# A change to a kernel

A Trainium2 kernel in raw Bass. Each change is traced through the code before it is run; then its result is given, and at the end why.

## The inputs

From the reference program:

~~~python
kernel_name = 'mk_decoder_preln_d2_seqx_r8_e20e03'
~~~

The reference program's inputs, by name, type and shape:

~~~text
x: float32 [64, 128, 128]
ctx_1024: float32 [64, 120, 128]
fside_BxS2_0: float32 [64, 120]
L0_attn_Wq: float32 [128, 128]
L0_attn_Wk: float32 [128, 128]
L0_attn_Wv: float32 [128, 128]
L0_attn_Wp: float32 [128, 128]
L0_attn_bp: float32 [128]
L0_xattn_Wq: float32 [128, 128]
L0_xattn_bq: float32 [128]
L0_xattn_Wk: float32 [128, 128]
L0_xattn_bk: float32 [128]
L0_xattn_Wv: float32 [128, 128]
L0_xattn_bv: float32 [128]
L0_xattn_Wo: float32 [128, 128]
L0_xattn_bo: float32 [128]
L0_ffn_Wm: float32 [128, 128]
L0_ffn_bm: float32 [128]
L0_ffn_expert_emb: float32 [16, 16]
L0_ffn_W1: float32 [16, 16, 64]
L0_ffn_b1: float32 [16, 64]
L0_ffn_W2: float32 [16, 64, 16]
L0_ffn_b2: float32 [16, 16]
L0_ffn_Wo: float32 [128, 128]
L0_ffn_bo: float32 [128]
L1_attn_wq: float32 [128, 128]
L1_attn_bq: float32 [128]
L1_attn_wk: float32 [128, 128]
L1_attn_bk: float32 [128]
L1_attn_wv: float32 [128, 128]
L1_attn_bv: float32 [128]
L1_attn_wo: float32 [128, 128]
L1_attn_bo: float32 [128]
L1_attn_rot_cos: float32 [512, 4]
L1_attn_rot_sin: float32 [512, 4]
L1_xattn_in_proj_weight: float32 [384, 128]
L1_xattn_in_proj_bias: float32 [384]
L1_xattn_out_proj_weight: float32 [128, 128]
L1_xattn_out_proj_bias: float32 [128]
L1_ffn_norm_scale: float32 [128]
L1_ffn_w_router: float32 [8, 128]
L1_ffn_w_up: float32 [8, 512, 128]
L1_ffn_w_down: float32 [8, 128, 256]
~~~

## The kernel

This version passes the check below. Parts that the changes do not touch are left out, as marked.

~~~python
import math
from contextlib import ExitStack
import concourse.bass as bass
from concourse import mybir
F32, F32R = mybir.dt.float32, mybir.dt.float32r
ACT = mybir.ActivationFunctionType
ALU = mybir.AluOpType
AX = mybir.AxisListType
BATCH, SEQ, EMB, CTX = 64, 128, 128, 120
HEADS, HD = 16, 8
G = 2
class Step:
    def __init__(self, i, off):
        self.i, self.off, self.static, self.ring = i, off, isinstance(i, int), off % 2
    def back(self, n):
        return Step(self.i, self.off - n)
    def count(self, per_step, plus):
        return self.i * (2 * per_step) + (self.off * per_step + plus)
    def half(self, per_use, uses=0):
        return self.i * per_use + (self.off // 2 + uses) * per_use
    def ds(self, n):
        return bass.ds(self.i * (2 * n) + self.off * n, n)
    def ds1(self, n, b):
        return bass.ds(self.i * (2 * n) + (self.off * n + b), 1)
def need(eng, sem, value):
    if not isinstance(value, int) or value > 0:
        eng.wait_ge(sem, value)
class Semaphores:
    def __init__(self, nc, ctx, tag):
        self.nc, self.tag, self.made = nc, tag, []
        ctx.callback(self.zero)
    def __call__(self, name):
        self.made.append(self.nc.alloc_semaphore(f"{self.tag}_{name}"))
        return self.made[-1]
    def zero(self):
        self.nc.all_engine_barrier()
        self.nc.clear_and_free_semaphores(self.made)
        self.nc.all_engine_barrier()
def raw_words(ap):
    return ap.bitcast(F32)
ALL_PHASES = ("a0", "c0", "f0", "a1", "c1", "f1")
SLOTS = 50
PLACES = {
# ... lines 44 to 53 left out
    "cross": {
# ... lines 55 to 61 left out
        "pool": {"high0": 50, "keys": 51, "values": 52, "bias": 103, "ctx": -96, "low": 5},
        "banks": [[('q', 0), ('v', 0)], [('k', 0), ('maxT', 1), ('xnT', -1)]],
    },
    "scrambled": {
# ... lines 66 to 70 left out
        "dve": {"stats": -50, "max": [51, 53, 55, 57, 60, 61, 63, 65], "group_k": 102, "y1": 204, "low": 6, "out0": 158, "group_v": 59,
                "norm": -38, "y0": 164, "v": 16, "spread": 67, "out1": 168, "vback": 69},
        "sp": {"values": 0, "key_part0": 1, "max_q": -48, "high1": 3, "key_part2": -46},
        "pool": {"key_part1": 0, "maxima": 51, "bias": 52, "low": 3, "max_k": -46, "high0": 5},
# ... lines 75 to 81 stand in the diff
    kn, qn = G * keys, G * SEQ
    scale = 1.0 if linear else 1.0 / math.sqrt(EMB if kind == "cross" else HD)
    q_blocks, k_stack, q_hi, k_blocks = stacks["q_blocks"], stacks["k_stack"], stacks["q_hi"], stacks["k_blocks"]
    steps_n = BATCH // G
    places = PLACES["cross" if cross else kind]
    PE_AT, ACT_AT, DVE_AT, SP_AT, POOL_AT, turns_of_bank = (places[n] for n in ("pe", "act", "dve", "sp", "pool", "banks"))
    bank_of = {name: n for n, turns in enumerate(turns_of_bank) for name, _ in turns}
    n_shift = 1
    ctx = ExitStack()
    with ctx:
        def sb(name, shape, dt=F32):
            return ctx.enter_context(nc.sbuf_tensor(f"{tag}_{name}", shape, dt))
        sem = Semaphores(nc, ctx, tag)
        def sem2(name):
            return [sem(f"{name}{r}") for r in range(2)]
# ... lines 97 to 117 left out
        outT, recip = sb("outT", [128, 2, 512]), sb("recip", [128, 2, HEADS])
        total_rows, total_eps = sb("total_rows", [128, 1]), sb("total_eps", [128, 1])
        attended, attendedT = sb("attended", [128, 2, EMB]), sb("attendedT", [128, 2, SEQ])
        banks = [ctx.enter_context(nc.psum_tensor(f"{tag}_bank{n}", [128, 512], F32)) for n in range(8)]
# ... lines 122 to 127 stand in the diff
        qhi_ready, qlo_ready, khi_ready, klo_ready = sem("qhi_ready"), sem("qlo_ready"), sem("khi_ready"), sem("klo_ready")
        transfers = {"stack": {"high0": 4, "high1": 4, "low": 4, "keys": 3}, "max": {"max_q": 1, "max_k": 4},
                     "key_parts": {"key_part0": 4, "key_part1": 4, "key_part2": 4}}
        if scrambled:
# ... lines 132 to 134 left out
        landed = {use: {queue: sem2(f"{use}_{n}") for n, (queue, count) in enumerate(counts.items()) if count} for use, counts in per_queue.items()}
# ... lines 136 to 138 left out
        scoresT_mm, probs_ready, values_mm = sem("scoresT_mm"), sem("probs_ready"), sem("values_mm")
        ones_made, outT_ready, out_mm, eps_made, recip_ready = sem("ones_made"), sem("outT_ready"), sem("out_mm"), sem("eps_made"), sem("recip_ready")
        attended_ready, attT_mm, attT_ready = sem("attended_ready"), sem("attT_mm"), sem("attT_ready")
        y_mm, y_added = sem("y_mm"), sem("y_added")
        if cross:
            ctx_loaded = sem2("ctx_loaded")
        if linear:
            feat_act, feat_done = sem("feat_act"), sem("feat_done")
        else:
            shift_in = sem2("shift_in")
            scores_mm, max_done, maxT_mm, maxT_ready = sem("scores_mm"), sem("max_done"), sem("maxT_mm"), sem("maxT_ready")
        if scrambled:
            max_spread_done, queries_made = sem("max_spread_done"), sem("queries_made")
            vT_ready, vback_mm, v_in = sem("vT_ready"), sem("vback_mm"), sem2("v_in")
            q_in = sem2("q_in")
            q_grouped, k_grouped, v_grouped = sem("q_grouped"), sem("k_grouped"), sem("v_grouped")
            rope_in, rope_mul, rope_add, rope_done = sem("rope_in"), sem("rope_mul"), sem("rope_add"), sem("rope_done")
# ... lines 156 to 162 left out
        def rows_of(parts, r, part, j):
            return raw_words(parts[:, r, part, 64 * j:64 * j + 64] if scrambled else parts[32 * j:32 * j + 32, r, part, :])
# ... lines 165 to 168 left out
        def live(s):
            return not s.static or 0 <= s.off < steps_n
# ... lines 171 to 173 left out
        def starts(t):
            return t.static and t.off == 0
# ... lines 176 to 198 left out
        def place_maxima(eng, s):
# ... lines 200 to 202 left out
            eng.dma_start(raw_words(q_blocks[s.ring][96:97, :, :]), raw_words(negmaxT[:, s.ring, :])).then_inc(shift_in[s.ring], 16)
        def place_high_queries(eng, s, rep):
# ... lines 205 to 207 left out
            for j in range(4):
                at = 32 * rep + 8 * j
                eng.dma_start(raw_words(q_blocks[s.ring][at:at + 8, j, :]), rows_of(q_parts, s.ring, 0, j)).then_inc(landed["stack"][eng.engine][s.ring], 16)
        def place_low_queries(eng, s):
# ... lines 212 to 214 left out
            for j in range(4):
                eng.dma_start(raw_words(q_blocks[s.ring][64 + 8 * j:72 + 8 * j, j, :]), rows_of(q_parts, s.ring, 1, j)).then_inc(landed["stack"][eng.engine][s.ring], 16)
        def place_keys(eng, s):
# ... lines 218 to 223 left out
            for rep, part in ((0, 0), (1, 1), (2, 0)):
                eng.dma_start(raw_words(k_stack[r][32 * rep:32 * rep + 32, :4 * kn]), raw_words(k_parts[:, r, part, :])).then_inc(landed["stack"][eng.engine][r], 16)
        def place_key_part(eng, s, rep):
# ... lines 227 to 230 left out
            for j in range(4):
                at = 32 * rep + 8 * j
                eng.dma_start(raw_words(k_placed[at:at + 8, s.ring, :]), rows_of(k_parts, s.ring, rep % 2, j)).then_inc(landed["key_parts"][eng.engine][s.ring], 16)
# ... lines 234 to 240 left out
        def place_max_queries(eng, s):
# ... lines 242 to 249 left out
            if scrambled:
                for j in range(4):
                    eng.dma_start(raw_words(q_placed[8 * j:8 * j + 8, r, :]), rows_of(q_parts, r, 0, j)).then_inc(q_in[r], 16)
            else:
                eng.dma_start(raw_words(q_hi[r][0:32, :]), raw_words(q_parts[:, r, 0, :])).then_inc(landed["max"][eng.engine][r], 16)
        def place_max_keys(eng, s):
# ... lines 256 to 259 left out
            for j in range(4):
                eng.dma_start(raw_words(k_blocks[s.ring][8 * j:8 * j + 8, j, :4 * kn]), rows_of(k_parts, s.ring, 0, j)).then_inc(landed["max"][eng.engine][s.ring], 16)
        def load_ctx(eng, s):
            need(eng, v_mm, s.count(1, -1))
            pass_waits(eng)
            eng.dma_start(ctxT[:, s.ring, :].rearrange("e (b s) -> e b s", b=G), dram["ctx"][s.ds(G), :, :].rearrange("b e s -> e b s")).then_inc(ctx_loaded[s.ring], 16)
        def place_stacks(eng, at, t, slot):
            if "ctx" in at and (s := due(t, slot, at["ctx"])):
# ... lines 268 to 287 left out
        with nc.Block() as block:
            @block.sync
            def _(sp):
                sp.dma_start(raw[:, 0, :] if scrambled else wq[:], dram["wq"]).then_inc(weights_in, 16)
                sp.dma_start(raw[:, 1, :] if scrambled else wk[:], dram["wk"]).then_inc(weights_in, 16)
                sp.dma_start(wv[:], dram["wv"]).then_inc(weights_in, 16)
                sp.dma_start(wo[:], dram["wo"]).then_inc(weights_in, 16)
                sp.dma_start(bo[:], dram["bo"].broadcast_to([128, EMB])).then_inc(weights_in, 16)
                if scrambled:
                    sp.dma_start(raw_b[:, 0, :], dram["bq"]).then_inc(weights_in, 16)
                    sp.dma_start(raw_b[:, 1, :], dram["bk"]).then_inc(weights_in, 16)
                    sp.dma_start(bv[:, 0:1], dram["bv"]).then_inc(weights_in, 16)
                    sp.dma_start(rot[:, 0, :], dram["cos"].broadcast_to([128, 4])).then_inc(rope_in, 16)
                    sp.dma_start(rot[:, 1, :], dram["sin"].broadcast_to([128, 4])).then_inc(rope_in, 16)
                    sp.wait_ge(rope_done, 1)
                    sp.dma_start(bq[:], rot_b[0:1, 0, :]).then_inc(rope_in, 16)
                    sp.dma_start(bk[:], rot_b[0:1, 1, :]).then_inc(rope_in, 16)
                elif not linear:
# ... lines 306 to 317 stand in the diff
                pool.wait_ge(ones_made, 2)
                pool.wait_ge(weights_in, 16 * n_weights)
                def add_bias(s):
                    pool.wait_ge(xn_done, s.count(1, 1))
                    pool.tensor_tensor(x_sb[:, s.ds(G), :], x_sb[:, s.ds(G), :],
                                       bo[:].unsqueeze(1).broadcast_to([128, G, EMB]), ALU.add).then_inc(x_biased, 1)
                def extend_values(s):
                    r = s.ring
                    pool.wait_ge(vraw_ready, s.count(1, 1))
                    need(pool, values_mm, s.back(1).count(32, 0))
                    pass_waits(pool)
                    values_in = v_ext[:keys, r, :, :, 0:HD]
                    raw_in = v_raw[:keys, r].rearrange("p b (h d) -> p b h d", h=HEADS)
                    if weighted:
                        a = const["abundance"][:keys, s.ds(G)].unsqueeze(2)
                        for b in range(G):
                            a_b = const["abundance"][:keys, s.ds1(G, b)]
                            pool.tensor_tensor(values_in[:, b], raw_in[:, b], a_b.unsqueeze(2).broadcast_to([keys, HEADS, HD]), ALU.mult)
                        pool.tensor_copy(v_ext[:keys, r, :, :, HD], a.broadcast_to([keys, G, HEADS])).then_inc(v_ready, 1)
                    else:
                        for b in range(G):
                            last = pool.tensor_copy(values_in[:, b], raw_in[:, b])
                        last.then_inc(v_ready, 1)
                def step(t):
                    for slot in range(SLOTS):
                        place_stacks(pool, POOL_AT, t, slot)
                        if s := due(t, slot, POOL_AT["bias"]):
# ... lines 345 to 350 stand in the diff
                act.preload_act_table_set("natural_log_exp_and_others")
                def rstd_of(s):
                    act.wait_ge(mv_done, s.count(1, 1))
                    act.activation(logvar[:, s.ring, :], mv[:, s.ring, :, 1], ACT.Ln, bias=const["eps_ln"][:]).then_inc(logvar_done, 1)
# ... lines 355 to 357 left out
                def take_out(s, b):
# ... lines 359 to 363 left out
                    act.activation(dst, src, ACT.Identity, bias=total_eps[:] if linear else const["zero"][:]).then_inc(outT_ready, 1)
                def features(t):
                    for w, mm in enumerate((q_mm, k_mm)):
# ... lines 367 to 371 left out
                def high_parts(t):
                    r = t.ring
                    for w, (mm, hi, parts, bias, n) in enumerate(((q_mm, qhi_ready, q_parts, bq, qn), (k_mm, khi_ready, k_parts, bk, kn))):
# ... lines 375 to 385 left out
                            wait_landed(act, "key_parts", t, 0)
                        act.activation(parts[:, r, 0, :], src, ACT.Identity, bias=const["zero"][:] if linear else bias[:]).then_inc(hi, 1)
                def take_maxima(B):
                    act.wait_ge(maxT_mm, B.count(1, 1))
# ... lines 390 to 395 stand in the diff
                def take_inputs(t):
                    r = t.ring
                    bank = misc[bank_of["xnT"]]
                    act.wait_ge(xnT_mm, t.count(1, 1))
# ... lines 400 to 445 left out
            @block.vector
            def _(dve):
                def row_block(s, b):
                    return x_sb[:, s.ds1(G, b), :].rearrange("p a e -> p (a e)")
# ... lines 450 to 478 left out
                def set_up():
                    dve.wait_ge(weights_in, 16 * n_weights)
                    if scrambled:
                        ident = const["ident"][:]
# ... lines 483 to 490 left out
                        for src, rows in ((raw, 128), (raw_b, 1)):
                            for w in range(2):
                                out = (wq, wk)[w][:] if rows == 128 else rot_b[:, w, :]
                                pair = src[:, w, :].rearrange("p (i e f) -> p e i f", e=2, f=16)
                                turned = out.rearrange("p (i e f) -> p e i f", e=2, f=16)
                                cos, sin = (rot[0:rows, n, :].unsqueeze(2).broadcast_to([rows, 4, 16]) for n in range(2))
                                for e, (p, q, op) in enumerate(((cos, sin, ALU.subtract), (sin, cos, ALU.add))):
                                    need(dve, rope_add, turns)
                                    dve.tensor_tensor(rope_tmp[0:rows, 0], pair[:, 0], p, ALU.mult).then_inc(rope_mul, 1)
                                    dve.tensor_tensor(rope_tmp[0:rows, 1], pair[:, 1], q, ALU.mult).then_inc(rope_mul, 1)
# ... lines 501 to 512 left out
                def low_parts(t):
                    r = t.ring
                    for w, (hi, lo, parts, bias, n) in enumerate(((qhi_ready, qlo_ready, q_parts, bq, qn), (khi_ready, klo_ready, k_parts, bk, kn))):
# ... lines 516 to 533 left out
                        else:
                            dve.tensor_tensor(v_raw[:keys, r], src, bv[:keys].unsqueeze(1).broadcast_to([keys, G, EMB]), ALU.add).then_inc(vraw_ready, 1)
                def group_values(B):
                    dve.wait_ge(v_in[B.ring], B.half(16 * 4, 1))
# ... lines 538 to 543 stand in the diff
                def take_values_back(B):
                    dve.wait_ge(vback_mm, B.count(1, 1))
                    need(dve, values_mm, B.back(1).count(32, 0))
                    dve.tensor_copy(v_ext[:, B.ring, :, :, 0:HD], misc[bank_of["vback"]][:, 0:G * EMB].rearrange("p (b h d) -> p b h d", b=G, h=HEADS)).then_inc(v_ready, 1)
                def maximum(B, n):
                    b, g = divmod(n, 4)
                    dve.wait_ge(scores_mm, B.count(8, n + 1))
                    if n == 0:
                        need(dve, maxT_mm, B.count(1, -1))
                    dve.tensor_reduce(out=negmax[:, B.ring, :].rearrange("p (j q) -> p j q", j=4)[:, :, g * G + b],
                                      in_=score_ps[n % 2][:, 0:4 * keys].rearrange("p (j k) -> p j k", j=4),
                                      axis=AX.X, op=ALU.max, negate=True).then_inc(max_done, 1)
                def spread_maxima(B):
                    dve.wait_ge(max_done, B.count(8, 8))
                    dve.wait_ge(queries_made, 2)
                    need(dve, maxT_mm, B.count(1, 0))
                    dve.tensor_tensor(max_spread[:], negmax[:, B.ring, :].unsqueeze(2).broadcast_to([128, 16 * G, 8]),
                                      query_r[:].unsqueeze(1).broadcast_to([128, 16 * G, 8]), ALU.mult).then_inc(max_spread_done, 1)
                def mask(C, n):
                    dve.wait_ge(scoresT_mm, C.count(8, n + 1))
                    need(dve, values_mm, C.count(32, 4 * n - 28))
# ... lines 565 to 570 stand in the diff
                        dve.tensor_tensor(total_eps[:], total_rows[:], const["eps_den"][:], ALU.mult).then_inc(eps_made, 1)
                    if starts(t):
                        set_up()
                    for slot in range(SLOTS):
# ... lines 575 to 597 left out
                            group_values(s)
                        if scrambled and (s := due(t, slot, DVE_AT["spread"])):
                            spread_maxima(s)
                        if scrambled and (s := due(t, slot, DVE_AT["group_k"])):
# ... lines 602 to 607 stand in the diff
                rows = 96 if linear else 97
                def used(name, s):
                    if name in ("q", "k") and linear:
                        return feat_act, s.count(2, 1 + (name == "k"))
# ... lines 612 to 618 left out
                def take_bank(name, s):
                    turns = turns_of_bank[bank_of[name]]
                    at = [n for n, _ in turns].index(name)
                    s = Step(s.i, s.off + turns[at][1])
                    while True:
# ... lines 624 to 627 left out
                        if s.static and s.off < 0:
# ... lines 629 to 633 left out
                def transpose_out(s, b):
                    pe.wait_ge(outT_ready, s.count(2, b + 1))
                    need(pe, y_added, s.count(2, b))
                    for g in range(4):
                        last = pe.transpose(post[:, g * 128:(g + 1) * 128], outT[:, b, g * SEQ:(g + 1) * SEQ], const["ident"][:])
                    last.then_inc(out_mm, 1)
                def transpose_attended(s, b):
                    pe.wait_ge(attended_ready, s.count(2, b + 1))
                    pe.transpose(post[:, 0:SEQ], attended[:, b, :], const["ident"][:]).then_inc(attT_mm, 1)
# ... lines 643 to 645 left out
                def transpose_maxima(B):
                    take_bank("maxT", B)
                    if scrambled:
                        pe.wait_ge(queries_made, 4)
                        pe.wait_ge(max_spread_done, B.count(1, 1))
# ... lines 651 to 655 left out
                    else:
                        pe.wait_ge(max_done, B.count(8, 8))
                        pe.transpose(misc[bank_of["maxT"]][0:16 * G, 0:SEQ], negmax[:, B.ring, :], const["ident"][:]).then_inc(maxT_mm, 1)
                def transpose_inputs(t):
# ... lines 660 to 662 left out
                    for b in range(G):
                        last = pe.transpose(misc[bank_of["xnT"]][:, b * SEQ:(b + 1) * SEQ], xn[:, r, b, :], const["ident"][:])
# ... lines 665 to 685 left out
                def transpose_values(B):
                    pe.wait_ge(v_grouped, B.count(1, 1))
                    take_bank("vback", B)
                    pass_waits(pe)
                    for b in range(G):
                        for g in range(4):
                            at = b * EMB + 32 * g
                            last = pe.transpose(misc[bank_of["vback"]][:, at:at + 32], head(v_stack[:], g, b, SEQ), const["ident"][:32, :32])
                    last.then_inc(vback_mm, 1)
                def scores(B, n):
                    b, g = divmod(n, 4)
                    if n == 0:
                        wait_landed(pe, "max", B, 1)
                        if scrambled:
                            pe.wait_ge(q_grouped, B.count(1, 1))
                    need(pe, max_done, B.count(8, n - 1))
                    pe.matmul(score_ps[n % 2][:, 0:4 * keys], head(q_hi[B.ring][:], g, b, SEQ), heads4(k_blocks[B.ring][:], g, b, keys),
                              start=True, stop=True).then_inc(scores_mm, 1)
                def scores_transposed(C, n):
# ... lines 705 to 712 left out
                    pe.matmul(scoreT_ps[n % 2][:keys, :], head(k_stack[C.ring][0:rows], g, b, keys), heads4(q_blocks[C.ring][0:rows], g, b, SEQ),
# ... lines 714 to 757 left out
class ExpertPhase:
    def __init__(self, nc, ctx, tag):
        self.nc, self.ctx, self.tag, self.steps_n = nc, ctx, tag, BATCH // GF
        self.sem = Semaphores(nc, ctx, tag)
    def sb(self, name, shape, dt=F32):
        return self.ctx.enter_context(self.nc.sbuf_tensor(f"{self.tag}_{name}", shape, dt))
    def live(self, s):
        return not s.static or 0 <= s.off < self.steps_n
# ... lines 766 to 774 left out
def experts_phase(nc, x_sb, const, ins):
    NH, NE, D, I = 8, 16, 16, 64
    PAIRS, UNITS, HID_BANKS = 32, 8, 5
    ROWS = 3 * D + 2
    with ExitStack() as ctx:
        ph = ExpertPhase(nc, ctx, "f0")
        sb, sem, live = ph.sb, ph.sem, ph.live
# ... lines 782 to 789 left out
        mv = sb("mv", [128, BATCH, 2])
        logvar, rstd = sb("logvar", [128, BATCH]), sb("rstd", [128, BATCH])
# ... lines 792 to 801 left out
        stats = spread[0][:, 0, 0:6 * BATCH].rearrange("p (b s) -> p b s", s=6)
# ... lines 803 to 805 left out
        hid_ps = ctx.enter_context(nc.psum_tensor("f0_hid", [128, HID_BANKS, TOK], F32))
        exp_ps = ctx.enter_context(nc.psum_tensor("f0_exp", [128, 2, TOK], F32))
        misc = ctx.enter_context(nc.psum_tensor("f0_misc", [128, TOK], F32))
        stack_free, spread_free = sem("stack_free"), sem("spread_free")
        stats_seen, loaded, zeroed, w1_split, prepared = sem("stats_seen"), sem("loaded"), sem("zeroed"), sem("w1_split"), sem("prepared")
        stats_done, mv_done, logvar_done, rstd_done, xn_done, x_biased = (sem(n) for n in (
            "stats_done", "mv_done", "logvar_done", "rstd_done", "xn_done", "x_biased"))
        xnT_mm, lnT_ready, h_mm, hT_ready, hhi_ready, hlo_ready = (sem(n) for n in (
            "xnT_mm", "lnT_ready", "h_mm", "hT_ready", "hhi_ready", "hlo_ready"))
        stacked = [sem(f"stacked{r}") for r in range(2)]
        logits_mm, shifted_ready, tanh_ready, den_free, den_ready, inv_ready, root_ready, squared, expd_ready, route_seq, share_ready = (sem(n) for n in (
            "logits_mm", "shifted_ready", "tanh_ready", "den_free", "den_ready", "inv_ready", "root_ready", "squared", "expd_ready", "route_seq", "share_ready"))
        sums_done, sum_ready, chosen_seq, chosen_ready, chosen_mm, wT_ready, w_stored = (sem(n) for n in (
            "sums_done", "sum_ready", "chosen_seq", "chosen_ready", "chosen_mm", "wT_ready", "w_stored"))
        spread_in = [[sem(f"spread_in{r}{half}") for half in range(2)] for r in range(2)]
        hid_mm, act_ready, exp_mm, prod_ready, comb_mm, combA_ready, comb_ready, y_mm, y_added = (sem(n) for n in (
# ... lines 822 to 831 left out
        with nc.Block() as block:
            @block.sync
            def _(sp):
                for dst, name in ((wm, "wm"), (bm, "bm"), (emb, "emb"), (w2, "w2"), (b2, "b2"), (wo, "wo"), (gather, "gather"), (w1_rows, "w1_rows")):
                    sp.dma_start(dst[:], ins[f"f0_{name}"]).then_inc(loaded, 16)
                sp.dma_start(bo[:], ins["f0_bo"].broadcast_to([128, EMB])).then_inc(loaded, 16)
                sp.dma_start(rank[:], ins["f0_rank"].broadcast_to([128, NE])).then_inc(loaded, 16)
                sp.wait_ge(zeroed, 1)
                for g in range(2):
                    for at in (0, D + 1, 2 * D + 2):
                        sp.dma_start(w1_raw[64 * g + at:64 * g + at + D, :], ins["f0_w1"]).then_inc(loaded, 16)
                    for at in (D, 2 * D + 1):
                        row = 64 * g + at
                        sp.dma_start(w1_raw[row:row + 1, :], ins["f0_b1"]).then_inc(loaded, 16)
                        for r in range(2):
                            sp.dma_start(raw_words(h_stack[r][row:row + 1, :, :]), const["ones"][0:16, :]).then_inc(loaded, 16)
                def step(t):
                    if live(t):
# ... lines 850 to 853 left out
                        for g in range(2):
                            for at, part in ((0, 0), (D + 1, 1), (2 * D + 2, 0)):
                                row = 64 * g + at
                                sp.dma_start(raw_words(h_stack[r][row:row + D, :, :]), raw_words(h_parts[64 * g:64 * g + 64, part, :])) \
# ... lines 858 to 870 left out
            def _(pool):
                pool.memset(w1_raw[:], 0.0).then_inc(zeroed, 1)
                pool.wait_ge(loaded, 16 * N_LOADS)
                pool.sem_inc(prepared, 1)
                def step(t):
                    if not live(t):
                        return
                    pool.wait_ge(hhi_ready, t.count(1, 1))
                    pool.wait_ge(hT_ready, t.count(1, 1))
                    need(pool, stacked[t.back(1).ring], t.back(1).half(96, 1) if not t.static or t.off > 0 else 0)
                    pool.tensor_tensor(h_parts[:, 1, :], hT[:], h_parts[:, 0, :], ALU.subtract).then_inc(hlo_ready, 1)
                    pool.wait_ge(xn_done, t.count(1, 1))
                    pool.tensor_tensor(x_sb[:, t.ds(GF), :], x_sb[:, t.ds(GF), :],
                                       bo[:].unsqueeze(1).broadcast_to([128, GF, EMB]), ALU.add).then_inc(x_biased, 1)
                    pool.wait_ge(tanh_ready, t.count(1, 1))
                    need(pool, inv_ready, t.count(1, 0))
                    pool.sem_inc(den_free, 1)
                    pool.tensor_scalar(den, expd[:], -1.0, 1.0, ALU.mult, ALU.add).then_inc(den_ready, 1)
                    pool.wait_ge(sum_ready, t.count(1, 1))
                    pool.wait_ge(expd_ready, t.count(1, 1))
                    need(pool, chosen_ready, t.count(1, 0))
                    pool.tensor_tensor(grp(expd[:]), grp(expd[:]), per_head(2), ALU.mult).then_inc(share_ready, 1)
                ph.run_steps(pool, step)
            @block.scalar
            def _(act):
                def rstd_of(n, tiles):
                    act.wait_ge(mv_done, n)
                    act.activation(logvar[:, tiles], mv[:, tiles, 1], ACT.Ln, bias=const["eps_ln"][:]).then_inc(logvar_done, 1)
                    act.wait_ge(logvar_done, n)
                    act.activation(rstd[:, tiles], logvar[:, tiles], ACT.Exp, scale=-0.5).then_inc(rstd_done, 1)
                act.preload_act_table_set("natural_log_exp_and_others")
                rstd_of(1, slice(0, GF))
                rstd_of(2, slice(GF, BATCH))
                act.preload_act_table(ACT.Gelu)
                def step(t):
                    M = t.back(1)
                    for n in range(PAIRS):
                        u = n // 4
                        if n == 10 and live(t):
                            act.wait_ge(shifted_ready, t.count(1, 1))
                            need(act, chosen_ready, t.count(1, 0))
                            act.activation(expd[:], shifted[:], ACT.Tanh, scale=0.125).then_inc(tanh_ready, 1)
                        if n == 14 and live(t):
                            act.wait_ge(root_ready, t.count(1, 1))
                            act.activation(expd[:], expd[:], ACT.Square).then_inc(squared, 1)
                        if n == 15 and live(t):
                            act.wait_ge(squared, t.count(1, 1))
                            act.activation(expd[:], expd[:], ACT.Square).then_inc(expd_ready, 1)
                        if live(M):
                            act.wait_ge(hid_mm, M.count(2 * PAIRS, 2 * n + 2))
                            if n % 4 == 0:
                                need(act, exp_mm, M.count(8 * UNITS, 8 * (u - 1)))
                            for k in (2 * n, 2 * n + 1):
                                act.activation(act_out[:, k % 16, :], hid_ps[:, k % HID_BANKS, :], ACT.Gelu).then_inc(act_ready, 1)
                ph.run_steps(act, step)
            @block.vector
            def _(dve):
# ... lines 928 to 937 left out
                def normalise(s):
                    dve.wait_ge(rstd_done, 1 if s.static and s.off == 0 else 2)
                    dve.wait_ge(mv_done, 1 if s.static and s.off == 0 else 2)
# ... lines 941 to 1067 left out
            def _(pe):
# ... lines 1069 to 1090 left out
                def combine(s, part, half):
                    pe.wait_ge(prod_ready, s.count(2 * UNITS, 8 * part + 2 * half + 6))
# ... lines 1093 to 1174 left out
def mixture_phase(nc, x_sb, const, ins):
    NE, HID = 8, 256
    with ExitStack() as ctx:
        ph = ExpertPhase(nc, ctx, "f1")
        sb, sem, live = ph.sb, ph.sem, ph.live
# ... lines 1180 to 1192 left out
        banks = [ctx.enter_context(nc.psum_tensor(f"f1_bank{n}", [128, 512], F32)) for n in range(7)]
        gate_ps, u_ps, y_ps, misc = banks[0:2], banks[2:4], banks[4:6], banks[6]
        eps_made = sem("eps_made")
        stats_seen, loaded, prepared, w_split, rest_seq = sem("stats_seen"), sem("loaded"), sem("prepared"), sem("w_split"), sem("rest_seq")
        stats_done, mv_done, logvar_done, rstd_done, xn_done, xr_done, skip_added = (sem(n) for n in (
            "stats_done", "mv_done", "logvar_done", "rstd_done", "xn_done", "xr_done", "skip_added"))
        xr_transposed, xT_ready, xhi_ready, xlo_ready, logits_mm, route_seq, second_exp, weights_ready = (sem(n) for n in (
            "xr_transposed", "xT_ready", "xhi_ready", "xlo_ready", "logits_mm", "route_seq", "second_exp", "weights_ready"))
        gate_mm, u_mm, silu_ready, h_ready, down_mm, y_added = (sem(n) for n in (
# ... lines 1202 to 1206 left out
        with nc.Block() as block:
            @block.sync
            def _(sp):
                for dst, name in ((w_raw, "w_up"), (wd, "wd"), (wr, "wr"), (norm_scale, "norm_scale")):
                    sp.dma_start(dst[:], ins[f"f1_{name}"]).then_inc(loaded, 16)
                sp.dma_start(rank[:], ins["f1_rank"].broadcast_to([128, NE])).then_inc(loaded, 16)
            @block.gpsimd
            def _(pool):
                pool.memset(eps_both[:], 1e-5 * 1e-6).then_inc(eps_made, 1)
                pool.wait_ge(loaded, 16 * 5)
                pool.sem_inc(prepared, 1)
                def step(t):
                    if live(t):
                        pool.wait_ge(xn_done, t.count(1, 1))
                        pool.wait_ge(xr_done, t.count(1, 1))
                        pool.tensor_tensor(x_sb[:, t.ds(GF), :], x_sb[:, t.ds(GF), :], xn[:], ALU.add).then_inc(skip_added, 1)
                ph.run_steps(pool, step)
            @block.scalar
            def _(act):
                act.wait_ge(eps_made, 1)
                def rstd_of(s):
                    act.wait_ge(mv_done, s.count(1, 1))
                    act.activation(logvar[:, s.ring, 0, :], mv[:, s.ring, :, 1], ACT.Ln, bias=const["eps_ln"][:])
                    act.activation(logvar[:, s.ring, 1, :], mv[:, s.ring, :, 1], ACT.Ln, bias=eps_both[:], scale=1.0 + 1e-6).then_inc(logvar_done, 1)
                    act.wait_ge(logvar_done, s.count(1, 1))
                    act.activation(rstd[:, s.ring, :, :], logvar[:, s.ring, :, :], ACT.Exp, scale=-0.5).then_inc(rstd_done, 1)
                act.preload_act_table_set("natural_log_exp_and_others")
                rstd_of(Step(0, 0))
                act.wait_ge(prepared, 1)
                def step(t):
                    M = t.back(1)
                    for k in range(NE):
                        if k == 1 and live(t):
                            act.wait_ge(xr_transposed, t.count(1, 1))
                            need(act, logits_mm, t.count(1, 0))
                            act.activation(x_hi[:, t.ring, :], misc[:], ACT.Identity, scale=norm_scale[:]).then_inc(xhi_ready, 1)
                            act.activation(xT[:], misc[:], ACT.Identity, scale=norm_scale[:]).then_inc(xT_ready, 1)
                        if k == 5 and (live(t) or live(t.back(-1))):
                            act.preload_act_table_set("natural_log_exp_and_others")
                            if live(t):
                                act.wait_ge(route_seq, t.count(8, 6))
                                act.activation(top[:, 4, :], top[:, 2, :], ACT.Exp).then_inc(second_exp, 1)
                            if live(t.back(-1)):
                                rstd_of(t.back(-1))
                            act.preload_act_table(ACT.Silu)
                        if live(M):
                            for n in (2 * k, 2 * k + 1):
                                act.wait_ge(gate_mm, M.count(16, n + 1))
                                need(act, h_ready, M.count(16, n - 1))
                                act.activation(silu[:, n % 2, :], gate_ps[n % 2][:], ACT.Silu).then_inc(silu_ready, 1)
                ph.run_steps(act, step)
            @block.vector
            def _(dve):
                def row_block(s, b):
                    return x_sb[:, s.ds1(GF, b), :].rearrange("p a e -> p (a e)")
# ... lines 1262 to 1354 left out
            @block.tensor
            def _(pe):
# ... lines 1357 to 1370 left out
                def step(t):
                    M = t.back(1)
                    for k in range(NE):
                        if k == 0 and live(t):
                            pe.wait_ge(xr_done, t.count(1, 1))
                            need(pe, route_seq, t.count(8, 0))
                            for b in range(GF):
                                last = pe.transpose(misc[:, b * SEQ:(b + 1) * SEQ], xr[:, b, :], const["ident"][:])
# ... lines 1379 to 1398 left out
def expert_layouts(a, np):
# ... lines 1400 to 1404 left out
    for g in range(2):
        for jj, jp in enumerate(jp_order):
# ... lines 1407 to 1418 left out
    for tag, name in (("a0", "L0_attn_Wp"), ("c0", "L0_xattn_Wo"), ("a1", "L1_attn_wo"), ("c1", "L1_xattn_out_proj_weight")):
        d[f"{tag}_wo"] = np.ascontiguousarray(a[name].T)
    d["ctx"] = np.ascontiguousarray(a["ctx_1024"].transpose(0, 2, 1))
# ... lines 1422 to 1433 left out
def setup_constants(nc, ctx, ins):
    def sb(name, shape, dt=F32):
        return ctx.enter_context(nc.sbuf_tensor(name, shape, dt))
    x_sb = sb("x_sb", [128, BATCH, EMB])
# ... lines 1438 to 1451 stand in the diff
            pool.memset(const["ones"][:], 1.0).then_inc(made, 1)
            pool.wait_ge(made, 2)
            pool.affine_select(out=const["ident"][:], in_=const["ident"][:], compare_op=ALU.not_equal, fill=1.0, base=0,
                               pattern=[[-1, 128]], channel_multiplier=1)
            pool.affine_select(out=const["causal"][:], in_=const["ones"][:], compare_op=ALU.is_ge, fill=0.0, base=0,
                               pattern=[[1, 128]], channel_multiplier=-1)
        @block.vector
# ... lines 1459 to 1466 stand in the diff
        "q_blocks": [sb(f"q_blocks{r}", [128, 4, 4 * G * SEQ]) for r in range(2)],
        "k_blocks": [sb(f"k_blocks{r}", [128, 4, 4 * G * SEQ]) for r in range(2)],
# ... lines 1469 to 1503 stand in the diff
        attention_pair("stacks1", (("scrambled", "a1"), ("weighted", "c1")))
        if "f1" in phases:
            mixture_phase(nc, x_sb, const, ins)
        stored = ctx.enter_context(nc.semaphore("stored"))
        with nc.Block() as block:
            @block.sync
            def _(sp):
                for part in range(4):
                    n = BATCH // 4
                    sp.dma_start(out[part * n:(part + 1) * n].rearrange("b s e -> s b e"), x_sb[:, part * n:(part + 1) * n, :]).then_inc(stored, 16)
                sp.wait_ge(stored, 64)
def layouts(a):
# ... lines 1516 to 1528 left out
    d = {"x": a["x"], "ctx": a["ctx_1024"], "abundance": t(a["fside_BxS2_0"])}
# ... lines 1530 to 1546 left out
def kernel(**inputs):
# ... lines 1548 to 1553 left out
    args = {name[3:]: nc.dram_tensor(name, a.shape, mybir.dt.from_np(a.dtype), kind="ExternalInput").ap() for name, a in arrays.items()}
    out = nc.dram_tensor("out", (BATCH, SEQ, EMB), F32, kind="ExternalOutput").ap()
    decoder(nc, args, out)
    return _run(nc, [arrays], core_ids=[0]).results[0]["out"]
~~~

## The check

Each version is built for the chip and then run in the instruction-level simulator with its race detector on. The run must end, and the outputs must be finite and agree with the reference within bounds. A version can fail by a data race, a semaphore race, a deadlock, NaN or inf, wrong values, a read of memory that it has not written, or a refusal by the build. The simulator fills memory that was never written with NaN and refuses most reads of bytes that still belong to an earlier tile.

## Change 1, to the kernel above

~~~diff
--- before.py
+++ after.py
@@ -75,7 +75,7 @@
         "banks": [[('k', 0), ('vback', 1), ('xnT', -1)], [('q', 0), ('v', 0), ('maxT', 1)]],
     },
 }
-def attention_phase(nc, kind, tag, x_sb, const, stacks, dram):
+def attention_phase(nc, kind, tag, x_sb, const, stacks, dram, fresh, x_dram=None):
     cross = kind in ("cross", "weighted")
     linear, scrambled, weighted = kind == "linear", kind == "scrambled", kind == "weighted"
     keys = CTX if cross else SEQ
@@ -122,6 +122,8 @@
         misc, score_ps, scoreT_ps, out_ps, post = banks[0:2], banks[2:4], banks[4:6], banks[6], banks[7]
         passed = {eng.engine: sem(f"passed_{name}") for name, eng in (("dve", nc.vector), ("pool", nc.gpsimd), ("pe", nc.tensor), ("sp", nc.sync))}
         weights_in, stats_done, mv_done = sem("weights_in"), sem("stats_done"), sem("mv_done")
+        zeroed, blocks_zeroed = sem("zeroed"), sem("blocks_zeroed")
+        x_quarter, x_rest = sem("x_quarter"), sem("x_rest")
         logvar_done, rstd_done, xn_done, x_biased = sem("logvar_done"), sem("rstd_done"), sem("xn_done"), sem("x_biased")
         xnT_mm, q_mm, k_mm, v_mm = sem("xnT_mm"), sem("q_mm"), sem("k_mm"), sem("v_mm")
         lnT_ready, vraw_ready, v_ready = sem("lnT_ready"), sem("vraw_ready"), sem("v_ready")
@@ -306,12 +308,30 @@
                     sp.dma_start(bq[:], dram["bq"]).then_inc(weights_in, 16)
                     sp.dma_start(bk[:], dram["bk"]).then_inc(weights_in, 16)
                     sp.dma_start(bv[:], dram["bv"].broadcast_to([128, EMB])).then_inc(weights_in, 16)
+                if x_dram:
+                    n = BATCH // 4
+                    for part in range(4):
+                        sp.dma_start(x_sb[:, part * n:(part + 1) * n, :], x_dram["x"][part * n:(part + 1) * n].rearrange("b s e -> s b e")) \
+                            .then_inc(x_rest if part else x_quarter, 16)
+                    sp.dma_start(const["abundance"][:CTX, :], x_dram["abundance"]).then_inc(x_rest, 16)
+                if fresh:
+                    sp.wait_ge(zeroed, 8)
+                    sp.wait_ge(blocks_zeroed, 2)
                 def step(t):
                     for slot in range(SLOTS):
                         place_stacks(sp, SP_AT, t, slot)
                 run_steps(sp, step)
             @block.gpsimd
             def _(pool):
+                if fresh:
+                    for r in range(2):
+                        pool.memset(raw_words(k_stack[r][:]), 0.0).then_inc(zeroed, 1)
+                        pool.memset(raw_words(q_hi[r][:]), 0.0).then_inc(zeroed, 1)
+                        pool.memset(raw_words(k_blocks[r][:]), 0.0).then_inc(zeroed, 1)
+                    pool.wait_ge(zeroed, 6)
+                    for r in range(2):
+                        pool.memset(raw_words(k_stack[r][96:97, :]), 1.0).then_inc(zeroed, 1)
+                        pool.wait_ge(zeroed, 7 + r)
                 pool.memset(v_ext[:], 0.0).then_inc(ones_made, 1)
                 pool.wait_ge(ones_made, 1)
                 pool.memset(v_ext[:, :, :, :, HD:HD + 1], 1.0).then_inc(ones_made, 1)
@@ -345,6 +365,9 @@
                             add_bias(s)
                         if not scrambled and (s := due(t, slot, POOL_AT["values"])):
                             extend_values(s)
+                if fresh:
+                    pool.wait_ge(zeroed, 8)
+                    pool.wait_ge(blocks_zeroed, 2)
                 run_steps(pool, step)
             @block.scalar
             def _(act):
@@ -390,6 +413,8 @@
                     need(act, shift_in[B.ring], B.half(16 * n_shift))
                     act.activation(negmaxT[:, B.ring, :], misc[bank_of["maxT"]][0:negmaxT.shape[0], 0:negmaxT.shape[2]], ACT.Copy).then_inc(maxT_ready, 1)
                 def group_q(t):
+                    if fresh and t.static and t.off == 0:
+                        act.wait_ge(zeroed, 8)
                     act.wait_ge(q_in[t.ring], t.half(16 * 4, 1))
                     need(act, scores_mm, t.back(1).count(8, 0))
                     act.activation(grouped(q_hi[t.ring][0:32, :]), placed(q_placed[:, t.ring, :]), ACT.Copy).then_inc(q_grouped, 1)
@@ -538,6 +563,8 @@
                     need(dve, vback_mm, B.count(1, 0))
                     dve.tensor_copy(grouped(v_stack[:]), placed(v_placed[:, B.ring, :])).then_inc(v_grouped, 1)
                 def group_keys(B):
+                    if fresh and B.static and B.off == 0:
+                        dve.wait_ge(zeroed, 8)
                     wait_landed(dve, "key_parts", B, 1)
                     need(dve, scoresT_mm, B.back(1).count(8, 0))
                     dve.tensor_copy(grouped(k_stack[B.ring][0:96, :]), placed(k_placed[0:96, B.ring, :])).then_inc(k_grouped, 1)
@@ -565,6 +592,8 @@
                     dve.tensor_tensor(probs[:, n, :].rearrange("p (j c) -> p j c", j=4), scoreT_ps[n % 2][:].rearrange("p (j c) -> p j c", j=4),
                                       const["causal"][:].unsqueeze(1).broadcast_to([128, 4, SEQ]), ALU.mult).then_inc(probs_ready, 1)
                 def step(t):
+                    if x_dram and t.static and t.off == 2:
+                        dve.wait_ge(x_rest, 64)
                     if t.static and t.off == -3 and linear:
                         dve.tensor_reduce(out=total_rows[:], in_=const["ident"][:].rearrange("p (j c) -> p j c", j=4)[:, :, HD], axis=AX.X, op=ALU.max).then_inc(eps_made, 1)
                         dve.wait_ge(eps_made, 1)
@@ -602,6 +631,11 @@
                             group_keys(s)
                         if scrambled and (s := due(t, slot, DVE_AT["vback"])):
                             take_values_back(s)
+                if fresh:
+                    for r in range(2):
+                        dve.memset(raw_words(q_blocks[r][:]), 0.0).then_inc(blocks_zeroed, 1)
+                if x_dram:
+                    dve.wait_ge(x_quarter, 16)
                 run_steps(dve, step)
             @block.tensor
             def _(pe):
@@ -1438,14 +1472,8 @@
     const = {name: sb(f"const_{name}", shape) for name, shape in (
         ("ident", [128, 128]), ("ones", [128, 128]), ("causal", [128, 128]), ("eps_ln", [128, 1]), ("eps_den", [128, 1]),
         ("zero", [128, 1]), ("abundance", [128, BATCH]))}
-    made, loaded = ctx.enter_context(nc.semaphore("made")), ctx.enter_context(nc.semaphore("loaded"))
+    made = ctx.enter_context(nc.semaphore("made"))
     with nc.Block() as block:
-        @block.sync
-        def _(sp):
-            for part in range(4):
-                n = BATCH // 4
-                sp.dma_start(x_sb[:, part * n:(part + 1) * n, :], ins["x"][part * n:(part + 1) * n].rearrange("b s e -> s b e")).then_inc(loaded, 16)
-            sp.dma_start(const["abundance"][:CTX, :], ins["abundance"]).then_inc(loaded, 16)
         @block.gpsimd
         def _(pool):
             pool.memset(const["ident"][:], 0.0).then_inc(made, 1)
@@ -1459,8 +1487,8 @@
         def _(dve):
             for name, value in (("eps_ln", 1e-5), ("eps_den", 1e-6), ("zero", 0.0)):
                 dve.memset(const[name][:], value)
-    return x_sb, const, loaded
-def setup_stacks(nc, ctx, tag, loaded):
+    return x_sb, const
+def setup_stacks(nc, ctx, tag):
     def sb(name, shape):
         return ctx.enter_context(nc.sbuf_tensor(f"{tag}_{name}", shape, F32R))
     stacks = {
@@ -1469,35 +1497,18 @@
         "k_stack": [sb(f"k_stack{r}", [128, 4 * G * SEQ]) for r in range(2)],
         "q_hi": [sb(f"q_hi{r}", [128, 4 * G * SEQ]) for r in range(2)],
     }
-    zeroed = Semaphores(nc, ctx, tag)("zeroed")
-    with nc.Block() as block:
-        @block.sync
-        def _(sp):
-            sp.wait_ge(loaded, 16 * 5)
-        @block.gpsimd
-        def _(pool):
-            for r in range(2):
-                pool.memset(stacks["k_stack"][r][:].bitcast(F32), 0.0).then_inc(zeroed, 1)
-                pool.memset(stacks["q_hi"][r][:].bitcast(F32), 0.0).then_inc(zeroed, 1)
-                pool.memset(stacks["k_blocks"][r][:].bitcast(F32), 0.0).then_inc(zeroed, 1)
-            pool.wait_ge(zeroed, 6)
-            for r in range(2):
-                pool.memset(stacks["k_stack"][r][96:97, :].bitcast(F32), 1.0)
-        @block.vector
-        def _(dve):
-            for r in range(2):
-                dve.memset(stacks["q_blocks"][r][:].bitcast(F32), 0.0)
     return stacks
 def decoder(nc, ins, out, phases=ALL_PHASES):
     with ExitStack() as ctx:
-        x_sb, const, loaded = setup_constants(nc, ctx, ins)
+        x_sb, const = setup_constants(nc, ctx, ins)
         def attention_pair(tag, pair):
             with ExitStack() as pair_ctx:
                 pair = [(kind, p) for kind, p in pair if p in phases]
-                stacks = setup_stacks(nc, pair_ctx, tag, loaded) if pair or tag == "stacks0" else None
-                for kind, p in pair:
+                stacks = setup_stacks(nc, pair_ctx, tag) if pair or tag == "stacks0" else None
+                for n, (kind, p) in enumerate(pair):
                     names = [k for k in ("wq", "wk", "wv", "wo", "bo", "bq", "bk", "bv", "cos", "sin") if f"{p}_{k}" in ins]
-                    attention_phase(nc, kind, p, x_sb, const, stacks, {**{k: ins[f"{p}_{k}"] for k in names}, "ctx": ins["ctx"]})
+                    attention_phase(nc, kind, p, x_sb, const, stacks, {**{k: ins[f"{p}_{k}"] for k in names}, "ctx": ins["ctx"]},
+                                    fresh=n == 0, x_dram=ins if p == "a0" else None)
         attention_pair("stacks0", (("linear", "a0"), ("cross", "c0")))
         if "f0" in phases:
             experts_phase(nc, x_sb, const, ins)
~~~

### Trace

1. Hunks in order.
   - `attention_phase` gains `fresh` and `x_dram=None`.
   - Four semaphores are allocated per attention phase: `zeroed`, `blocks_zeroed`, `x_quarter`, `x_rest`.
   - SP issues the four `x_sb` loads and the `abundance` load after the weights, then waits `zeroed` 8 and `blocks_zeroed` 2 when fresh.
   - Pool zeroes `k_stack`, `q_hi` and `k_blocks` and writes 1.0 to row 96 of `k_stack`. Before `run_steps` it waits on both semaphores.
   - ACT `group_q` and DVE `group_keys` wait `zeroed` 8 at step 0.
   - DVE waits `x_rest` 64 at static step 2, zeroes `q_blocks`, and waits `x_quarter` 16 before its steps.
   - `setup_constants` loses the loads and `loaded`. `setup_stacks` loses its Block and its semaphore. `decoder` passes `fresh=n == 0` and `x_dram` only for `a0`.

2. Counting `zeroed`. The loop `for r in range(2)` has three memsets with `.then_inc(zeroed, 1)`, so the total is 6. `pool.wait_ge(zeroed, 6)` can be met only by all six. The row write for r=0 gives 7 and is waited at `7 + 0`; r=1 gives 8 and is waited at `7 + 1`. The row writes overlap the earlier zero memset of `k_stack[r]`, and the wait at 6 separates them. The later waits at 8 need every increment, so no subset meets them.

3. Counting the load semaphores. Part 0 goes to `x_quarter` (16). Parts 1, 2, 3 and `abundance` go to `x_rest`, 4 x 16 = 64. Several DMAs share `x_rest`, and the Trainium skill's DMA page warns that intermediate values then prove nothing about one transfer. The only wait is for 64, the full sum. `x_quarter` has one DMA and a wait of 16. `weights_in` receives nothing new, so `16 * n_weights` keeps its meaning.

4. Can a step read `x_sb` before its part lands? One part is 64 // 4 = 16 batches, which is 8 steps at G = 2, so steps 0 to 7 lie in part 0. DVE waits `x_quarter` 16 before any step. At `t.off == 2` it waits 64 at the head of `step`, before the slot loop. Before that the last trip is t = 1. For statistics to touch step 8 there, a lead of seven steps would be needed. The steps known by name begin at -3 (`t.off == -3`), a lead of about three, giving step 4 at t = 1. The linear entry of `PLACES` is left out, so the exact lead is not shown.

5. Is step 2 static in `a0`, so that the wait is emitted at all? `run_steps` is left out. `live` returns True for every non-static step, so a loop must begin only after all its delayed work is live. The scrambled table has `"y1": 204`, which is four steps back, so there the static prologue must include steps 0 to 3. The linear table and any per-phase prologue length are not printed. Nothing printed makes step 2 dynamic, and this stays a residual doubt.

6. Other users of `x_sb`. Pool's `add_bias` first does `pool.wait_ge(xn_done, s.count(1, 1))`, and normalised rows come after DVE has waited for the load, so the order carries through. It touches part-0 batches while parts 1 to 3 may be landing; those bytes are disjoint. `abundance` is read under `weighted`, which is `c1`; DVE has waited 64 in `a0`, long before.

7. `q_blocks`: DVE memsets both rings and increments `blocks_zeroed` on each, total 2. Writers are `place_high_queries`, `place_low_queries` and `place_maxima`, which issue DMAs on their `eng`. SP waits 2 before `run_steps`, and so does Pool. In the scrambled table `high0`, `low` and `maxima` are on Pool and `high1` is on SP, so each is behind a wait. PE reads after `landed` counts and, for `place_maxima`, after `shift_in`, which follow those DMAs.

8. `k_stack` in `a1` is written by DVE: `dve.tensor_copy(grouped(k_stack[B.ring][0:96, :]), ...)`. Is ring 1 covered, given the wait only at `B.off == 0`? At 8 both rings are done, and DVE is in order, so step 1 follows. `group_k` at 102 puts step 0 at t = 2, static by the argument on 204. Row 96 of 1.0 is also covered by 8. PE's read is behind DVE's copy and `landed`.

9. `q_hi` in `a1` is written by ACT, and `group_q` waits 8 at step 0 for both rings. PE's `scores` waits `q_grouped`, so the untouched rows of `q_hi` are ordered too. `k_blocks` comes by `max_k` on Pool, which has waited 8. In `a0` and `c0` the stacks are filled by DMA; `c0` is not fresh and follows the `zero` barrier of the `a0` phase.

10. Could the new waits form a cycle? Pool's memsets are first on its queue and wait only on Pool. DVE's `q_blocks` memsets come before its step loop and wait for nothing. SP reaches the x loads in `a0` without a wait, since `linear` skips the rope branch, so `x_quarter` arrives. In `a1` SP stops at `rope_done`, which DVE's `set_up` gives at step 0; DVE reaches that without `zeroed` from SP. Pool at `blocks_zeroed` 2 needs only the early DVE memsets. ACT's and DVE's waits for 8 depend on Pool alone.

11. Removed Block. With it went an end-of-block ordering and SP's `loaded` wait for 80. Who now orders `ident`, written by Pool's `affine_select` without an increment, before DVE's `total_rows` reduce? The end of the `setup_constants` Block remains. In the old code the DVE `q_blocks` memset had no increment and was followed by SP DMAs into it across just one Block end, so one end is enough in this code. For `stacks1`, reused addresses follow the f0 phase's `Semaphores.zero`, which has two all-engine barriers.

12. Build side. `q_blocks`, `k_stack`, `q_hi` and `k_blocks` are unpacked in the phase; `raw_words` is the same bitcast; row 96 starts on a quadrant as before. No SBUF or PSUM is added. Semaphores rise by four per phase against the skill's 256 per core; the printed names in the phase stay far below that. No reference to `loaded` survives in attention code; f0 and f1 have their own.

13. Weighing: every zeroed buffer has a wait ahead of its first printed writer, the totals agree with the waits, and no cycle appears. The riskiest new access is DVE's read of parts 1 to 3 of `x_sb`, closed by `dve.wait_ge(x_rest, 64)` at step 2, provided that step is static. The forecast is a pass.

Verdict before the run: it passes the check (chance of passing: 87 in 100).

### Result

The version passed the check. It also gave the right result on a Trainium2 chip.

## Why change 1 passed

A near version failed with a data race:

~~~text
RaceCondition: Serialization hazard (Pool instruction with Q7 core 0 writing SBUF partitions 96-111 then Pool instruction with Q7 core 6 writing SBUF partitions 96-111): the earlier instruction is Pool instruction #17 and engine Pool is only synchronized with Pool instructions through #15 when the current instruction issues; two Q7 cores both reading, or both writing, the same 16 SBUF partitions at the same time can corrupt data and hang the Pool engine (seen on trn2 hardware). Make the Pool engine wait for the earlier instruction's completion before it issues the current one.
Earlier instruction:
[cut]
~~~

From that version to this one:

~~~diff
--- before.py
+++ after.py
@@ -332,4 +332,5 @@
                     for r in range(2):
                         pool.memset(raw_words(k_stack[r][96:97, :]), 1.0).then_inc(zeroed, 1)
+                        pool.wait_ge(zeroed, 7 + r)
                 pool.memset(v_ext[:], 0.0).then_inc(ones_made, 1)
                 pool.wait_ge(ones_made, 1)
~~~

The change moves the stack zeroing into the attention phase and puts Pool memsets directly in front of `pool.memset(v_ext[:], 0.0)`. The fragile place is the pair of one-row writes `pool.memset(raw_words(k_stack[r][96:97, :]), 1.0)`. Their operand starts at partition 96, so Q7 core 0 serves it. A full-height memset such as the one on `v_ext` starts at partition 0, so core 6 serves partitions 96-111. Two different cores then write the same 16 partitions, and consecutive Pool instructions are no barrier between Q7 cores. That the buffers differ does not help.

The line that keeps it right is `pool.wait_ge(zeroed, 7 + r)`, which makes Pool wait for each row write before the next memset.

The near version lacks only that line. Its message names core 0 writing partitions 96-111, then core 6 writing 96-111, with Pool synchronized only through #15 when #17 is the earlier instruction. The text is cut before the operands, but the line that cures it waits only on the row writes, and they are the printed Pool writes that start at partition 96, so the earlier instruction is one of them; the next full-height Pool write after them is the `v_ext` zeroing. The rule on same-partition cores comes from the message; the Trainium skill's GPSIMD page supplies that program order does not synchronise the cores. In the old code these row writes ended their Block.

The trace in hindsight. The forecast was right, but the trace did not identify the decisive hazard. Step 2 came nearest: it counted the waits `7 + 0` and `7 + 1` correctly, yet treated them only as semaphore totals and gave them no purpose against the following `v_ext` memset. Step 13 is false in "The riskiest new access is DVE's read of parts 1 to 3": the near run shows the break came from Pool's row writes, closed by `pool.wait_ge(zeroed, 7 + r)`. Steps 4, 5 and 8 rested on left-out lines for the lead and the static steps, and step 12 on an unfinished semaphore count; the pass settles these for the simulator, and the chip result was right too.

To carry over. When Pool memsets are moved next to other Pool work, compare start partitions: a write starting at partition 96 and a full-height write use different Q7 cores on 96-111, so look for a completion wait between them even when the buffers differ.
